# Transposing the last column block of the adjacency through a block-wise DMA load and a VectorE transpose, with the adjacency reloads paired into fewer DMAs

A Trainium2 kernel in raw Bass, reviewed for correctness before it was run.

## The reference

~~~python
import numpy as np
import jax
import jax.numpy as jnp
def _softmax(x, axis=-1):
    return jax.nn.softmax(x, axis=axis)
def _gelu(x):
    return jax.nn.gelu(x, approximate=True)
def _silu(x):
    return jax.nn.silu(x)
def _sigmoid(x):
    return jax.nn.sigmoid(x)
def _layernorm(x, axis=-1, eps=1e-05):
    m = jnp.mean(x, axis=axis, keepdims=True)
    v = jnp.var(x, axis=axis, keepdims=True)
    return (x - m) / jnp.sqrt(v + eps)
def _scatter_add(tgt, idx, src, axis=0):
    return tgt.at[idx].add(src)
def _segment_sum(src, seg, n):
    return jax.ops.segment_sum(src, seg, n)
kernel_name = 'mk_adj_preln_d1_adj_r2_6c73da'
def setup_inputs(seed: int=0):
    np.random.seed(seed)
    _w = jnp.asarray
    def _rec_inputs():
        import jax
        import jax.numpy as jnp
        _gk = jax.random.key(seed)
        x = -0.0005207 + 1.001 * jax.random.normal(jax.random.fold_in(_gk, 1), (16, 512, 128), jnp.float32)
        _a = jax.random.bernoulli(jax.random.fold_in(_gk, 2), 0.03125, (16, 512, 512))
        _a = jnp.logical_or(_a, jnp.swapaxes(_a, -1, -2))
        _a = jnp.logical_or(_a, jnp.eye(512, dtype=bool))
        _af = _a.astype(jnp.float32)
        _af = _af * jax.random.uniform(jax.random.fold_in(_gk, 3), (16, 512, 512), jnp.float32, 0.05, 1)
        adj = _af
        return (x, adj)
    x, adj = _rec_inputs()
    def _L0_gnn_setup():
        import jax, jax.numpy as jnp
        import numpy as np
        B, N, F = (8, 512, 128)
        OUT, REL = (128, 16)
        NADJ = 7
        key = jax.random.key(seed)
        k0, k1, k2, k3, k4 = jax.random.split(key, 5)
        features = jax.random.normal(k0, (B, N, F), dtype=jnp.float32)
        A1 = jax.random.uniform(k1, (B, N, N), dtype=jnp.float32)
        A2 = jax.random.uniform(k2, (B, N, N), dtype=jnp.float32)
        W = jax.random.normal(k3, (NADJ, F + REL, OUT), dtype=jnp.float32) * 0.05
        W_edges = jnp.ones((NADJ, REL), dtype=jnp.float32)
        b = jax.random.uniform(k4, (N, OUT), dtype=jnp.float32, minval=-0.05, maxval=0.05)
        return {'features': features, 'A1': A1, 'A2': A2, 'W': W, 'W_edges': W_edges, 'b': b}
    _L0_gnn_all = _L0_gnn_setup()
    _L0_gnn_in = {k: v for k, v in _L0_gnn_all.items() if k in ('W', 'W_edges', 'b')}
    del _L0_gnn_all
    return {'x': x, 'adj': adj, 'L0_gnn_W': _L0_gnn_in['W'], 'L0_gnn_W_edges': _L0_gnn_in['W_edges'], 'L0_gnn_b': _L0_gnn_in['b']}
def reference(x, adj, L0_gnn_W, L0_gnn_W_edges, L0_gnn_b):
    import jax
    import jax.numpy as jnp
    def _L0_gnn_ref(features, A1, A2, W, W_edges, b):
        import jax, jax.numpy as jnp
        import numpy as np
        B, N, F = (8, 512, 128)
        OUT, REL = (128, 16)
        NADJ = 7
        eye = jnp.zeros_like(A1) + jnp.eye(N, dtype=A1.dtype)
        shifted = jnp.roll(eye, 1, axis=0)
        A_fwd = [A1, A2, shifted]
        A_list = A_fwd + [jnp.swapaxes(a, 1, 2) for a in A_fwd]
        A_list.append(eye)
        A = jnp.stack(A_list, axis=0)
        HW = jnp.einsum('bnf,rfo->rbno', features, W[:, :F]) + jnp.einsum('rd,rdo->ro', W_edges, W[:, F:])[:, None, None, :]
        AHW = jnp.einsum('rbnm,rbmo->rbno', A, HW)
        out = jnp.max(AHW, axis=0) + b
        return out
    h = jnp.maximum(_layernorm(x, axis=-1), 0.0)
    x = x + _L0_gnn_ref(h, adj, adj, L0_gnn_W, L0_gnn_W_edges, L0_gnn_b)
    return x
_drawn_inputs = setup_inputs
def setup_inputs(seed=0):
    import zlib
    import numpy as np
    out = dict(_drawn_inputs(seed))
    spreads = {'L0_gnn_W_edges': (1.0, 0.2)}
    factors = {'L0_gnn_b': 8.0}
    for name, (base, spread) in spreads.items():
        noise = np.random.default_rng([zlib.crc32(name.encode()), seed]).standard_normal(out[name].shape)
        drawn = base * np.exp(spread * noise) if base else spread * noise
        out[name] = jnp.asarray(drawn.astype(out[name].dtype))
    for name, factor in factors.items():
        out[name] = (out[name] * factor).astype(out[name].dtype)
    return out
~~~

## The kernel before

This version passed the check below.

~~~python
from contextlib import ExitStack
import concourse.bass as bass
from concourse import mybir
def gnn_layer(nc, x, adj, W, W_edges, bias, out):
    fp32 = mybir.dt.float32
    fp32r = mybir.dt.float32r
    ALU = mybir.AluOpType
    ACT = mybir.ActivationFunctionType
    B, N, F = x.shape
    R, FE, O = W.shape
    REL = FE - F
    P = 128
    C = N // P
    EPS = 1e-5
    W_DVE = R // 2
    WARM = 8
    FWD, BWD, EYE = (0, 1), (3, 4), (2, 5, 6)
    ORDER = (*EYE, *FWD, *BWD)
    BANK = {EYE[0]: 0, EYE[1]: 1, FWD[0]: 2, FWD[1]: 0, BWD[0]: 2, BWD[1]: 0, EYE[2]: 1}
    SUMS_BANK = 1
    S = 2 * C
    Q = 32
    G = P // Q
    PAIRS = B // 2
    HALF = N // 2
    ctx = ExitStack()
    with ctx:
        def sb(name, shape, dt=fp32):
            return ctx.enter_context(nc.sbuf_tensor(name, shape, dt))
        def bank(name):
            return ctx.enter_context(nc.psum_tensor(name, [P, N], fp32))
        def sem(name):
            return ctx.enter_context(nc.semaphore(name))
        def pair(make, name, *args):
            return [make(f"{name}{q}", *args) for q in range(2)]
        ident = sb("ident", [P, P])
        minus_half, eps, minus_one = (sb(s, [P, C]) for s in ("minus_half", "eps", "minus_one"))
        w_sb = sb("w_sb", [P, R, O])
        w_hi = sb("w_hi", [P, R, O], fp32r)
        w_lo = sb("w_lo", [P, R, O], fp32r)
        we_sb = sb("we_sb", [R * REL, O])
        wedge = sb("wedge", [R * REL, 1])
        own_relation = sb("own_relation", [R * REL, R])
        wedge_cols = sb("wedge_cols", [R * REL, R])
        c_col = sb("c_col", [P, R])
        bias_sb = sb("bias_sb", [P, N])
        warm = sb("warm", [P, N], fp32r)
        a_sb = pair(sb, "a_sb", [P, C, N])
        a_hi = pair(sb, "a_hi", [P, C, N], fp32r)
        a_lo = pair(sb, "a_lo", [P, C, N], fp32r)
        at_hi = pair(sb, "at_hi", [P, C, N], fp32r)
        at_lo = pair(sb, "at_lo", [P, C, N], fp32r)
        x_sb = pair(sb, "x_sb", [P, C, F])
        xp_sb = sb("xp_sb", [P, N])
        xb_sb = pair(sb, "xb_sb", [P, N])
        h_sb = pair(sb, "h_sb", [P, C, F])
        h_hi = pair(sb, "h_hi", [P, C, F], fp32r)
        h_lo = pair(sb, "h_lo", [P, C, F], fp32r)
        ht_hi = pair(sb, "ht_hi", [P, N], fp32r)
        ht_lo = pair(sb, "ht_lo", [P, N], fp32r)
        stats = pair(sb, "stats", [P, C, 6])
        mean_var = pair(sb, "mean_var", [P, C, 2])
        var_eps = pair(sb, "var_eps", [P, C])
        neg_mean = pair(sb, "neg_mean", [P, C])
        rstd = pair(sb, "rstd", [P, C])
        shift = pair(sb, "shift", [P, C])
        sums = pair(sb, "sums", [P, 2, C])
        sum_rows = pair(sb, "sum_rows", [S, P])
        sum_all = pair(sb, "sum_all", [P, 2, N])
        fwd_hi = sb("fwd_hi", [P, N], fp32r)
        fwd_lo = sb("fwd_lo", [P, N], fp32r)
        bwd_hi = sb("bwd_hi", [P, N], fp32r)
        bwd_lo = sb("bwd_lo", [P, N], fp32r)
        best = pair(sb, "best", [P, N])
        turned = pair(sb, "turned", [P, N])
        o_sb = pair(sb, "o_sb", [P, N])
        at_ps = pair(bank, "at_ps")
        turn_ps = bank("turn_ps")
        fwd_ps = bank("fwd_ps")
        bwd_ps = bank("bwd_ps")
        rel_ps = [bank(f"rel_ps{i}") for i in range(3)]
        sums_dram = [nc.dram_tensor(f"sums_dram{q}", [S, P], fp32, kind="Internal").ap() for q in range(2)]
        def at_bank(b, i):
            return rel_ps[i] if isinstance(b, int) and b == 0 and i < 2 else at_ps[i % 2]
        w_loaded, we_loaded, wedge_loaded, bias_loaded = (
            sem(s) for s in ("w_loaded", "we_loaded", "wedge_loaded", "bias_loaded"))
        a_loaded = [[sem(f"a_loaded{q}_{j}") for j in range(C)] for q in range(2)]
        x_loaded, xp_loaded = pair(sem, "x_loaded"), sem("xp_loaded")
        out_stored = pair(sem, "out_stored")
        sums_stored, sums_spread = pair(sem, "sums_stored"), pair(sem, "sums_spread")
        ident_zeroed, ident_ready, consts_ready = sem("ident_zeroed"), sem("ident_ready"), sem("consts_ready")
        warm_zeroed = sem("warm_zeroed")
        own_relation_ready, wedge_cols_ready = sem("own_relation_ready"), sem("wedge_cols_ready")
        h0_ready, h0_hi_ready, h0_lo_ready = sem("h0_ready"), sem("h0_hi_ready"), sem("h0_lo_ready")
        c_multiplied, c_ready = sem("c_multiplied"), sem("c_ready")
        w_hi_ready, w_lo_ready = sem("w_hi_ready"), sem("w_lo_ready")
        bn_done, mean_var_ready, ve_ready, rstd_ready, shift_ready = (
            sem(s) for s in ("bn_done", "mean_var_ready", "ve_ready", "rstd_ready", "shift_ready"))
        h_ready, h_hi_ready, h_lo_ready = sem("h_ready"), sem("h_hi_ready"), sem("h_lo_ready")
        h_turned, ht_hi_ready, ht_lo_ready = sem("h_turned"), sem("ht_hi_ready"), sem("ht_lo_ready")
        a_hi_ready = [sem(f"a_hi_ready{j}") for j in range(C)]
        a_lo_ready = [sem(f"a_lo_ready{j}") for j in range(C)]
        a_turned = [sem(f"a_turned{i}") for i in range(C)]
        at_hi_ready = [sem(f"at_hi_ready{i}") for i in range(C)]
        at_lo_ready = [sem(f"at_lo_ready{i}") for i in range(C)]
        sums_turned, sum_rows_ready = sem("sums_turned"), sem("sum_rows_ready")
        xb_ready = sem("xb_ready")
        fwd_done, fwd_hi_ready, fwd_lo_ready = sem("fwd_done"), sem("fwd_hi_ready"), sem("fwd_lo_ready")
        bwd_done, bwd_hi_ready, bwd_lo_ready = sem("bwd_done"), sem("bwd_hi_ready"), sem("bwd_lo_ready")
        filled = {r: sem(f"filled{r}") for r in (*FWD, *BWD)}
        rel_done = [sem(f"rel_done{r}") for r in range(R)]
        joined = [sem(f"joined{r}") for r in range(R)]
        best_turned, out_ready = sem("best_turned"), sem("out_ready")
        half_filled, half_done, half_joined, half_stored = (
            sem(s) for s in ("half_filled", "half_done", "half_joined", "half_stored"))
        half_turned, half_out_ready = pair(sem, "half_turned"), pair(sem, "half_out_ready")
        def wait(eng, semaphore, count):
            if not isinstance(count, int) or count > 0:
                eng.wait_ge(semaphore, count)
        def after(k, q):
            return (k, 1) if q == 0 else (k + 1, 0)
        def before(k, q):
            return (k, 0) if q == 1 else (k - 1, 1)
        def is_batch(b, n):
            return isinstance(b, int) and b == n
        def rel_bank(b, r):
            return rel_ps[2] if isinstance(b, int) and b == 0 and r == EYE[1] else rel_ps[BANK[r]]
        def later_batches(eng, step):
            step(0, 1, 2)
            with eng.Fori(1, PAIRS - 1) as k:
                step(k, 0, 2)
                step(k, 1, 2)
            step(PAIRS - 1, 0, 1)
            step(PAIRS - 1, 1, 0)
        def by_blocks(nodes):
            return nodes.rearrange("(c n) (g f) -> g n c f", n=Q, f=Q)
        def store_half(queue, half, blocks):
            cols = slice(half * HALF, (half + 1) * HALF)
            queue.wait_ge(half_out_ready[half], 1)
            for g in blocks:
                queue.dma_start(by_blocks(out[B - 1, cols, :])[g],
                                o_sb[1][g * Q:(g + 1) * Q, cols].rearrange("n (c f) -> n c f", f=Q)
                                ).then_inc(half_stored, 16)
        block = ctx.enter_context(nc.Block())
        @block.sync
        def _(sp):
            def load_x(k, q):
                sp.dma_start(x_sb[q][:], x[2 * k + q, :, :].rearrange("(j p) f -> p j f", p=P)).then_inc(x_loaded[q], 16)
            def load_by_blocks(to, nodes, loaded):
                for g in range(G):
                    sp.dma_start(to[g * Q:(g + 1) * Q, :].rearrange("n (c f) -> n c f", f=Q),
                                 by_blocks(nodes)[g]).then_inc(loaded, 16)
            def store_by_blocks(nodes, held, stored):
                for g in range(G):
                    sp.dma_start(by_blocks(nodes)[g],
                                 held[g * Q:(g + 1) * Q, :].rearrange("n (c f) -> n c f", f=Q)).then_inc(stored, 16)
            def load_a(k, q, j):
                sp.dma_start(a_sb[q][:, j, :], adj[2 * k + q, j * P:(j + 1) * P, :]).then_inc(a_loaded[q][j], 16)
            def reload_x(k, q):
                sp.wait_ge(h_ready, 2 * k + q + 1)
                load_x(k + 1, q)
            def load_xp(k, q):
                wait(sp, xb_ready, 2 * k + q)
                load_by_blocks(xp_sb, x[2 * k + q, :, :], xp_loaded)
            def reload_a(k, q):
                b = 2 * k + q
                sp.wait_ge(a_turned[C - 1], b + 1)
                for j in range(C):
                    sp.wait_ge(a_lo_ready[j], b + 1)
                    load_a(k + 1, q, j)
            def spread_sums(k, q):
                b = 2 * k + q
                sp.wait_ge(sum_rows_ready, b + 1)
                sp.dma_start(sums_dram[q][:, :], sum_rows[q][:]).then_inc(sums_stored[q], 16)
                if is_batch(b, 0):
                    load_by_blocks(bias_sb, bias, bias_loaded)
                sp.wait_ge(sums_stored[q], 16 * (k + 1))
                sp.dma_start(sum_all[q][:].rearrange("p t n -> p (t n)"),
                             sums_dram[q].rearrange("s p -> (s p)").unsqueeze(0).to_broadcast([P, 2 * N])
                             ).then_inc(sums_spread[q], 16)
            def store(k, q):
                sp.wait_ge(out_ready, 2 * k + q + 1)
                store_by_blocks(out[2 * k + q, :, :], o_sb[q], out_stored[q])
            def step(k, q, more, stored=True):
                sums_first = is_batch(2 * k + q, 0) or is_batch(2 * k + q, B - 1)
                if sums_first:
                    spread_sums(k, q)
                if more:
                    reload_x(k, q)
                    reload_a(k, q)
                if stored:
                    store(k - 1, q)
                if not sums_first:
                    spread_sums(k, q)
                load_xp(k, q)
            load_x(0, 0)
            for j in range(C):
                load_a(0, 0, j)
            sp.wait_ge(a_loaded[0][0], 16)
            load_x(0, 1)
            sp.dma_start(w_sb[:], W[:, 0:F, :].rearrange("r f o -> f r o")).then_inc(w_loaded, 16)
            for j in range(C):
                load_a(0, 1, j)
            sp.dma_start(we_sb[:], W[:, F:FE, :]).then_inc(we_loaded, 16)
            with nc.allow_non_contiguous_dma(reason="a few hundred bytes, once"):
                sp.dma_start(wedge[:], W_edges.rearrange("r (d one) -> (r d) one", one=1)).then_inc(wedge_loaded, 16)
            step(0, 0, True, stored=False)
            step(0, 1, True, stored=False)
            with sp.Fori(1, PAIRS - 1) as k:
                step(k, 0, True)
                step(k, 1, True)
            step(PAIRS - 1, 0, False)
            step(PAIRS - 1, 1, False)
            store(PAIRS - 1, 0)
            for half in range(2):
                store_half(sp, half, range(0, G // 2))
            sp.wait_ge(out_stored[0], G * 16 * PAIRS)
            sp.wait_ge(out_stored[1], G * 16 * (PAIRS - 1))
            sp.wait_ge(half_stored, 2 * G * 16)
        @block.gpsimd
        def _(pool):
            def reciprocal_std(k, q):
                b = 2 * k + q
                pool.wait_ge(mean_var_ready, b + 1)
                wait(pool, h_ready, b - 1)
                pool.tensor_tensor(var_eps[q][:], mean_var[q][:, :, 1], eps[:], ALU.add)
                pool.tensor_tensor(neg_mean[q][:], mean_var[q][:, :, 0], minus_one[:], ALU.mult).then_inc(ve_ready, 1)
                pool.wait_ge(ve_ready, b + 1)
                pool.tensor_tensor(rstd[q][:], var_eps[q][:], minus_half[:], ALU.pow).then_inc(rstd_ready, 1)
                pool.wait_ge(rstd_ready, b + 1)
                pool.tensor_tensor(shift[q][:], neg_mean[q][:], rstd[q][:], ALU.mult).then_inc(shift_ready, 1)
            def split_a(k, q, j):
                b = 2 * k + q
                pool.wait_ge(a_hi_ready[j], b + 1)
                wait(pool, bwd_done, b - 1)
                pool.tensor_tensor(a_lo[q][:, j, :], a_sb[q][:, j, :], a_hi[q][:, j, :].bitcast(fp32),
                                   ALU.subtract).then_inc(a_lo_ready[j], 1)
            def split_h(k, q):
                b = 2 * k + q
                pool.wait_ge(h_hi_ready, b + 1)
                wait(pool, fwd_done, b - 1)
                wait(pool, bwd_done, b - 1)
                pool.tensor_tensor(h_lo[q][:], h_sb[q][:], h_hi[q][:].bitcast(fp32),
                                   ALU.subtract).then_inc(h_lo_ready, 1)
            def add_bias(k, q):
                b = 2 * k + q
                pool.wait_ge(xp_loaded, G * 16 * (b + 1))
                wait(pool, out_ready, b - 1)
                pool.tensor_tensor(xb_sb[q][:], xp_sb[:], bias_sb[:], ALU.add).then_inc(xb_ready, 1)
            def finish(k, q):
                b = 2 * k + q
                pool.wait_ge(best_turned, b + 1)
                pool.wait_ge(xb_ready, b + 1)
                wait(pool, out_stored[q], G * 16 * k)
                pool.tensor_tensor(o_sb[q][:], turned[q][:], xb_sb[q][:], ALU.add).then_inc(out_ready, 1)
            def first_step():
                ahead = (0, 1)
                split_a(0, 0, 2)
                split_a(0, 0, 3)
                reciprocal_std(*ahead)
                pool.wait_ge(w_hi_ready, 1)
                pool.tensor_tensor(w_lo[:, W_DVE:, :], w_sb[:, W_DVE:, :], w_hi[:, W_DVE:, :].bitcast(fp32),
                                   ALU.subtract).then_inc(w_lo_ready, 1)
            def step(k, q, left):
                if is_batch(2 * k + q, 1):
                    split_a(k, q, 0)
                    reciprocal_std(*after(k, q))
                    split_a(k, q, 1)
                    split_a(k, q, 2)
                    split_a(k, q, 3)
                    pool.wait_ge(bias_loaded, G * 16)
                else:
                    if left:
                        reciprocal_std(*after(k, q))
                    split_a(k, q, 2)
                    split_a(k, q, 3)
                    finish(k - 1, q)
                add_bias(*before(k, q))
                if left:
                    ahead = after(k, q)
                    split_h(*ahead)
                    split_a(*ahead, 0)
                    split_a(*ahead, 1)
            pool.memset(ident[:], 0.0).then_inc(ident_zeroed, 1)
            pool.memset(minus_half[:], -0.5)
            pool.memset(eps[:], EPS)
            pool.memset(minus_one[:], -1.0).then_inc(consts_ready, 1)
            pool.wait_ge(ident_zeroed, 1)
            pool.affine_select(out=ident[:], in_=ident[:], compare_op=ALU.not_equal, fill=1.0, base=0,
                               pattern=[[-1, P]], channel_multiplier=1).then_inc(ident_ready, 1)
            pool.wait_ge(consts_ready, 1)
            pool.wait_ge(ve_ready, 1)
            pool.tensor_tensor(rstd[0][:], var_eps[0][:], minus_half[:], ALU.pow).then_inc(rstd_ready, 1)
            first_step()
            later_batches(pool, step)
            add_bias(PAIRS - 1, 1)
            finish(PAIRS - 1, 0)
            pool.wait_ge(half_turned[0], 1)
            pool.wait_ge(xb_ready, B)
            pool.wait_ge(out_stored[1], G * 16 * (PAIRS - 1))
            pool.tensor_tensor(o_sb[1][:, 0:HALF], turned[1][:, 0:HALF], xb_sb[1][:, 0:HALF],
                               ALU.add).then_inc(half_out_ready[0], 1)
        @block.scalar
        def _(act):
            def round_a(k, q, j):
                b = 2 * k + q
                act.wait_ge(a_loaded[q][j], 16 * (k + 1))
                wait(act, bwd_done, b - 1)
                wait(act, sums_turned, b - 1)
                act.activation(a_hi[q][:, j, :], a_sb[q][:, j, :], ACT.Copy,
                               accum_out=sums[q][:, 0, j:j + 1]).then_inc(a_hi_ready[j], 1)
            def round_at(k, q, i):
                b = 2 * k + q
                act.wait_ge(a_turned[i], b + 1)
                wait(act, fwd_done, b - 1)
                wait(act, sums_turned, b - 1)
                act.activation(at_hi[q][:, i, :], at_bank(b, i)[:], ACT.Copy,
                               accum_out=sums[q][:, 1, i:i + 1]).then_inc(at_hi_ready[i], 1)
            def normalise(k, q):
                b = 2 * k + q
                act.wait_ge(x_loaded[q], 16 * (k + 1))
                act.wait_ge(shift_ready, b + 1)
                wait(act, h_lo_ready, b - 1)
                wait(act, h_turned, b - 1)
                for j in range(C):
                    last = act.activation(h_sb[q][:, j, :], x_sb[q][:, j, :], ACT.Relu,
                                          bias=shift[q][:, j:j + 1], scale=rstd[q][:, j:j + 1])
                last.then_inc(h_ready, 1)
            def round_ht(k, q):
                b = 2 * k + q
                act.wait_ge(h_turned, b + 1)
                wait(act, rel_done[EYE[-1]], b - 1)
                act.activation(ht_hi[q][:], turn_ps[:], ACT.Copy).then_inc(ht_hi_ready, 1)
            def round_fwd(k, q):
                b = 2 * k + q
                act.wait_ge(fwd_done, b + 1)
                wait(act, rel_done[FWD[-1]], b)
                act.activation(fwd_hi[:], fwd_ps[:], ACT.Copy).then_inc(fwd_hi_ready, 1)
            def round_bwd(k, q):
                b = 2 * k + q
                act.wait_ge(bwd_done, b + 1)
                wait(act, rel_done[BWD[-1]], b)
                act.activation(bwd_hi[:], bwd_ps[:], ACT.Copy).then_inc(bwd_hi_ready, 1)
            def take_sums(k, q, turned_ps=rel_ps[SUMS_BANK]):
                act.wait_ge(sums_turned, 2 * k + q + 1)
                wait(act, sums_stored[q], 16 * k)
                act.activation(sum_rows[q][:], turned_ps[0:S, 0:P], ACT.Copy).then_inc(sum_rows_ready, 1)
            def fill(k, q, r, to, after_it, cols=slice(0, N)):
                act.wait_ge(sums_spread[q], 16 * (k + 1))
                act.activation(to[:, cols], sum_all[q][:, 0 if r in FWD else 1, cols], ACT.Copy,
                               scale=c_col[:, r:r + 1]).then_inc(after_it, 1)
            def join_first(k, q):
                b = 2 * k + q
                r = ORDER[0]
                act.wait_ge(rel_done[r], b + 1)
                wait(act, best_turned, b - 1)
                act.activation(best[q][:], rel_bank(b, r)[:], ACT.Identity,
                               bias=c_col[:, r:r + 1]).then_inc(joined[r], 1)
            def first_step():
                ahead = (0, 1)
                act.wait_ge(w_loaded, 16)
                act.activation(w_hi[:], w_sb[:], ACT.Copy).then_inc(w_hi_ready, 1)
                take_sums(0, 0)
                round_at(*ahead, 0)
                round_at(*ahead, 1)
                normalise(*ahead)
                act.wait_ge(c_ready, 1)
                join_first(0, 0)
                round_fwd(0, 0)
                round_ht(*ahead)
                round_at(*ahead, 2)
                round_at(*ahead, 3)
                round_a(*ahead, 0)
                round_a(*ahead, 1)
            def step(k, q, left):
                b = 2 * k + q
                prev = before(k, q)
                second = is_batch(b, 1)
                if not second:
                    round_at(k, q, 2)
                    round_at(k, q, 3)
                if not left:
                    take_sums(k, q, at_ps[0])
                join_first(k, q)
                if second:
                    act.wait_ge(joined[EYE[1]], b)
                else:
                    act.wait_ge(joined[BWD[0]], b - 1)
                fill(*prev, FWD[0], rel_ps[BANK[FWD[0]]], filled[FWD[0]])
                if second:
                    round_a(k, q, 2)
                act.wait_ge(joined[EYE[0]], b + 1)
                fill(*prev, FWD[1], rel_ps[BANK[FWD[1]]], filled[FWD[1]])
                if second:
                    round_a(k, q, 3)
                    round_bwd(*prev)
                if left:
                    ahead = after(k, q)
                    normalise(*ahead)
                act.wait_ge(joined[FWD[0]], b)
                fill(*prev, BWD[0], rel_ps[BANK[BWD[0]]], filled[BWD[0]])
                if left:
                    round_at(*ahead, 0)
                    take_sums(k, q)
                else:
                    round_fwd(k, q)
                act.wait_ge(joined[FWD[1]], b)
                fill(*prev, BWD[1], rel_ps[BANK[BWD[1]]], filled[BWD[1]])
                if left:
                    round_at(*ahead, 1)
                    round_ht(*ahead)
                    round_fwd(k, q)
                    for j in range(C):
                        round_a(*ahead, j)
                    round_bwd(k, q)
            act.wait_ge(consts_ready, 1)
            act.activation(neg_mean[1][:], minus_one[:], ACT.Copy)
            def normalise_chunk(j):
                act.activation(h_sb[0][:, j, :], x_sb[0][:, j, :], ACT.Relu, bias=shift[0][:, j:j + 1],
                               scale=rstd[0][:, j:j + 1]).then_inc(h_ready if j == C - 1 else h0_ready, 1)
            round_a(0, 0, 0)
            round_a(0, 0, 1)
            act.wait_ge(x_loaded[0], 16)
            act.wait_ge(shift_ready, 1)
            for j in range(C):
                normalise_chunk(j)
            round_a(0, 0, 2)
            round_a(0, 0, 3)
            for i in range(C):
                round_at(0, 0, i)
            round_ht(0, 0)
            first_step()
            later_batches(act, step)
            k, q = PAIRS - 1, 1
            act.wait_ge(joined[BWD[0]], B - 1)
            fill(k, q, FWD[0], rel_ps[BANK[FWD[0]]], filled[FWD[0]])
            act.wait_ge(joined[BWD[1]], B - 1)
            fill(k, q, FWD[1], rel_ps[BANK[FWD[1]]], filled[FWD[1]])
            act.wait_ge(fwd_lo_ready, B)
            fill(k, q, BWD[0], fwd_ps, filled[BWD[0]])
            round_bwd(k, q)
            act.wait_ge(joined[EYE[2]], B)
            fill(k, q, BWD[1], rel_ps[BANK[EYE[2]]], half_filled, slice(0, HALF))
            act.wait_ge(bwd_lo_ready, B)
            fill(k, q, BWD[1], bwd_ps, filled[BWD[1]], slice(HALF, N))
            for half in range(2):
                store_half(act, half, range(G // 2, G))
        @block.vector
        def _(dve):
            def moments(k, q):
                dve.wait_ge(x_loaded[q], 16 * (k + 1))
                for j in range(C):
                    last = dve.bn_stats(stats[q][:, j, :], x_sb[q][:, j, :])
                last.then_inc(bn_done, 1)
            def mean_and_variance(q):
                for j in range(C):
                    last = dve.bn_aggr(mean_var[q][:, j, :], stats[q][:, j, :])
                last.then_inc(mean_var_ready, 1)
            def round_h(k, q):
                b = 2 * k + q
                dve.wait_ge(h_ready, b + 1)
                wait(dve, fwd_done, b - 1)
                wait(dve, bwd_done, b - 1)
                dve.tensor_copy(h_hi[q][:], h_sb[q][:]).then_inc(h_hi_ready, 1)
            def split_at(k, q, i):
                b = 2 * k + q
                dve.wait_ge(at_hi_ready[i], b + 1)
                wait(dve, fwd_done, b - 1)
                dve.tensor_tensor(at_lo[q][:, i, :], at_bank(b, i)[:], at_hi[q][:, i, :].bitcast(fp32),
                                  ALU.subtract).then_inc(at_lo_ready[i], 1)
            def split_ht(k, q):
                b = 2 * k + q
                dve.wait_ge(ht_hi_ready, b + 1)
                wait(dve, rel_done[EYE[-1]], b - 1)
                dve.tensor_tensor(ht_lo[q][:], turn_ps[:], ht_hi[q][:].bitcast(fp32),
                                  ALU.subtract).then_inc(ht_lo_ready, 1)
            def split_fwd(k, q):
                dve.wait_ge(fwd_hi_ready, 2 * k + q + 1)
                dve.tensor_tensor(fwd_lo[:], fwd_ps[:], fwd_hi[:].bitcast(fp32),
                                  ALU.subtract).then_inc(fwd_lo_ready, 1)
            def split_bwd(k, q):
                dve.wait_ge(bwd_hi_ready, 2 * k + q + 1)
                dve.tensor_tensor(bwd_lo[:], bwd_ps[:], bwd_hi[:].bitcast(fp32),
                                  ALU.subtract).then_inc(bwd_lo_ready, 1)
            def join(k, q, r, held=None):
                b = 2 * k + q
                held = rel_bank(b, r) if held is None else held
                dve.wait_ge(rel_done[r], b + 1)
                dve.wait_ge(joined[ORDER[ORDER.index(r) - 1]], b + 1)
                if r in EYE:
                    dve.scalar_tensor_tensor(out=best[q][:], in0=held[:], scalar=c_col[:, r:r + 1],
                                             in1=best[q][:], op0=ALU.add, op1=ALU.max).then_inc(joined[r], 1)
                else:
                    dve.tensor_tensor(best[q][:], held[:], best[q][:], ALU.max).then_inc(joined[r], 1)
            def turn_best(k, q):
                b = 2 * k + q
                dve.wait_ge(joined[ORDER[-1]], b + 1)
                wait(dve, out_ready, b - 1)
                dve.transpose(turned[q][:], best[q][:]).then_inc(best_turned, 1)
            def first_step():
                ahead = (0, 1)
                dve.wait_ge(w_hi_ready, 1)
                dve.tensor_tensor(w_lo[:, :W_DVE, :], w_sb[:, :W_DVE, :], w_hi[:, :W_DVE, :].bitcast(fp32),
                                  ALU.subtract).then_inc(w_lo_ready, 1)
                dve.wait_ge(own_relation_ready, 1)
                dve.wait_ge(wedge_loaded, 16)
                dve.tensor_tensor(wedge_cols[:], wedge[:].to_broadcast([R * REL, R]), own_relation[:],
                                  ALU.mult).then_inc(wedge_cols_ready, 1)
                split_at(*ahead, 0)
                split_at(*ahead, 1)
                dve.wait_ge(c_multiplied, 1)
                dve.tensor_copy(c_col[:], rel_ps[0][:, 0:R]).then_inc(c_ready, 1)
                round_h(*ahead)
                dve.wait_ge(h_hi_ready, 2)
                dve.tensor_tensor(h_lo[1][:], h_sb[1][:], h_hi[1][:].bitcast(fp32),
                                  ALU.subtract).then_inc(h_lo_ready, 1)
                split_fwd(0, 0)
                split_ht(*ahead)
                split_at(*ahead, 2)
                join(0, 0, EYE[1])
                join(0, 0, EYE[2])
                moments(1, 0)
                dve.wait_ge(bn_done, 3)
                mean_and_variance(0)
                split_at(*ahead, 3)
            def step(k, q, left):
                b = 2 * k + q
                prev = before(k, q)
                if not is_batch(b, 1):
                    split_at(k, q, 2)
                    split_at(k, q, 3)
                split_bwd(*prev)
                join(k, q, EYE[1])
                join(*prev, FWD[0])
                if left:
                    ahead = after(k, q)
                    round_h(*ahead)
                join(*prev, FWD[1])
                if left:
                    split_at(*ahead, 0)
                else:
                    split_fwd(k, q)
                if left > 1:
                    moments(k + 1, q)
                join(*prev, BWD[0])
                if left > 1:
                    dve.wait_ge(bn_done, b + 3)
                if left:
                    split_at(*ahead, 1)
                if left > 1:
                    mean_and_variance(q)
                if left:
                    split_fwd(k, q)
                join(*prev, BWD[1])
                if left:
                    split_ht(*ahead)
                else:
                    turn_best(*prev)
                join(k, q, EYE[2])
                if left:
                    turn_best(*prev)
            dve.memset(warm[:].bitcast(fp32), 0.0).then_inc(warm_zeroed, 1)
            dve.wait_ge(ident_ready, 1)
            dve.tensor_reduce(own_relation[:], ident[0:R * REL, 0:R * REL].rearrange("p (r d) -> p r d", d=REL),
                              mybir.AxisListType.X, ALU.add).then_inc(own_relation_ready, 1)
            moments(0, 0)
            dve.wait_ge(bn_done, 1)
            mean_and_variance(0)
            dve.wait_ge(mean_var_ready, 1)
            dve.wait_ge(consts_ready, 1)
            dve.tensor_tensor(var_eps[0][:], mean_var[0][:, :, 1], eps[:], ALU.add).then_inc(ve_ready, 1)
            def split_a(j):
                dve.wait_ge(a_hi_ready[j], 1)
                dve.tensor_tensor(a_lo[0][:, j, :], a_sb[0][:, j, :], a_hi[0][:, j, :].bitcast(fp32),
                                  ALU.subtract).then_inc(a_lo_ready[j], 1)
            def round_h_chunk(j):
                last = j == C - 1
                dve.wait_ge(h_ready if last else h0_ready, 1 if last else j + 1)
                dve.tensor_copy(h_hi[0][:, j, :], h_sb[0][:, j, :]).then_inc(h_hi_ready if last else h0_hi_ready, 1)
            def split_h_chunk(j):
                last = j == C - 1
                dve.wait_ge(h_hi_ready if last else h0_hi_ready, 1 if last else j + 1)
                dve.tensor_tensor(h_lo[0][:, j, :], h_sb[0][:, j, :], h_hi[0][:, j, :].bitcast(fp32),
                                  ALU.subtract).then_inc(h_lo_ready if last else h0_lo_ready, 1)
            split_a(0)
            dve.wait_ge(rstd_ready, 1)
            dve.scalar_tensor_tensor(out=shift[0][:], in0=mean_var[0][:, :, 0], scalar=-1.0, in1=rstd[0][:],
                                     op0=ALU.mult, op1=ALU.mult).then_inc(shift_ready, 1)
            split_a(1)
            for j in range(C):
                round_h_chunk(j)
                split_h_chunk(j)
            moments(0, 1)
            dve.wait_ge(bn_done, 2)
            mean_and_variance(1)
            for i in range(C):
                split_at(0, 0, i)
            split_ht(0, 0)
            first_step()
            later_batches(dve, step)
            k, q = PAIRS - 1, 1
            split_bwd(k, q)
            join(k, q, FWD[0])
            join(k, q, FWD[1])
            join(k, q, BWD[0], fwd_ps)
            dve.wait_ge(joined[BWD[0]], B)
            dve.wait_ge(out_ready, B - 2)
            for half, (held, done, count) in enumerate(((rel_ps[BANK[EYE[2]]], half_done, 1),
                                                        (bwd_ps, rel_done[BWD[1]], B))):
                cols = slice(half * HALF, (half + 1) * HALF)
                dve.wait_ge(done, count)
                dve.tensor_tensor(best[q][:, cols], held[:, cols], best[q][:, cols], ALU.max).then_inc(half_joined, 1)
                dve.wait_ge(half_joined, half + 1)
                dve.transpose(turned[q][:, cols], best[q][:, cols]).then_inc(half_turned[half], 1)
            cols = slice(HALF, N)
            dve.wait_ge(half_turned[1], 1)
            dve.wait_ge(xb_ready, B)
            dve.wait_ge(out_stored[1], G * 16 * (PAIRS - 1))
            dve.tensor_tensor(o_sb[q][:, cols], turned[q][:, cols], xb_sb[q][:, cols], ALU.add).then_inc(half_out_ready[1], 1)
        @block.tensor
        def _(pe):
            def turn_a(k, q, i):
                b = 2 * k + q
                if i == 0:
                    for j in range(C):
                        pe.wait_ge(a_loaded[q][j], 16 * (k + 1))
                if i >= 2:
                    pe.wait_ge(at_lo_ready[i - 2], b + 1)
                else:
                    pe.wait_ge(at_lo_ready[i + 2], b)
                for j in range(C):
                    last = pe.transpose(at_bank(b, i)[:, j * P:(j + 1) * P], a_sb[q][:, j, i * P:(i + 1) * P], ident[:])
                last.then_inc(a_turned[i], 1)
            def turn_h(k, q):
                b = 2 * k + q
                pe.wait_ge(h_ready, b + 1)
                wait(pe, ht_lo_ready, b)
                for j in range(C):
                    last = pe.transpose(turn_ps[:, j * P:(j + 1) * P], h_sb[q][:, j, :], ident[:])
                last.then_inc(h_turned, 1)
            def turn_sums(k, q, to=rel_ps[SUMS_BANK]):
                b = 2 * k + q
                pe.wait_ge(a_hi_ready[C - 1], b + 1)
                pe.wait_ge(at_hi_ready[C - 1], b + 1)
                if is_batch(b, 0):
                    pe.wait_ge(at_lo_ready[1], 1)
                pe.transpose(to[0:S, 0:P], sums[q][:].rearrange("p t c -> p (t c)"), ident[:]).then_inc(sums_turned, 1)
            def passes(out, w_hi_, w_lo_, m_hi, m_lo, start, stop, onto=False):
                pe.matmul(out, w_hi_, m_hi, start=start, stop=False, skip_group_check=onto)
                pe.matmul(out, w_hi_, m_lo, start=False, stop=False, skip_group_check=onto)
                return pe.matmul(out, w_lo_, m_hi, start=False, stop=stop, skip_group_check=onto)
            def bwd(k, q, j):
                b = 2 * k + q
                if isinstance(b, int) and b == 0 and j < C - 1:
                    pe.wait_ge(h0_hi_ready, j + 1)
                    pe.wait_ge(h0_lo_ready, j + 1)
                elif j == 0 or (isinstance(b, int) and b == 0):
                    pe.wait_ge(h_hi_ready, b + 1)
                    pe.wait_ge(h_lo_ready, b + 1)
                if j == 0:
                    wait(pe, bwd_lo_ready, b)
                pe.wait_ge(a_hi_ready[j], b + 1)
                pe.wait_ge(a_lo_ready[j], b + 1)
                last = passes(bwd_ps[:], h_hi[q][:, j, :], h_lo[q][:, j, :], a_hi[q][:, j, :], a_lo[q][:, j, :],
                              j == 0, j == C - 1)
                if j == C - 1:
                    last.then_inc(bwd_done, 1)
            def fwd(k, q, i):
                b = 2 * k + q
                if i == 0:
                    pe.wait_ge(h_hi_ready, b + 1)
                    pe.wait_ge(h_lo_ready, b + 1)
                    wait(pe, fwd_lo_ready, b)
                pe.wait_ge(at_hi_ready[i], b + 1)
                pe.wait_ge(at_lo_ready[i], b + 1)
                last = passes(fwd_ps[:], h_hi[q][:, i, :], h_lo[q][:, i, :], at_hi[q][:, i, :], at_lo[q][:, i, :],
                              i == 0, i == C - 1)
                if i == C - 1:
                    last.then_inc(fwd_done, 1)
            def eye(k, q, r):
                b = 2 * k + q
                if r == EYE[0]:
                    pe.wait_ge(ht_hi_ready, b + 1)
                    pe.wait_ge(ht_lo_ready, b + 1)
                    if is_batch(b, 1):
                        pe.wait_ge(joined[EYE[0]], 1)
                    else:
                        wait(pe, joined[BWD[1]], b - 1)
                elif r == EYE[1]:
                    wait(pe, joined[EYE[2]], b)
                else:
                    pe.wait_ge(sum_rows_ready, b + 1)
                    if not (isinstance(b, int) and b == 0):
                        pe.wait_ge(joined[EYE[1]], b + 1)
                passes(rel_bank(b, r)[:], w_hi[:, r, :], w_lo[:, r, :], ht_hi[q][:], ht_lo[q][:],
                       True, True).then_inc(rel_done[r], 1)
            def along(k, q, r, to=None):
                b = 2 * k + q
                to = rel_ps[BANK[r]] if to is None else to
                pe.wait_ge(filled[r], b + 1)
                if r in FWD:
                    hi, lo = fwd_hi, fwd_lo
                    pe.wait_ge(fwd_hi_ready, b + 1)
                    pe.wait_ge(fwd_lo_ready, b + 1)
                else:
                    hi, lo = bwd_hi, bwd_lo
                    pe.wait_ge(bwd_hi_ready, b + 1)
                    pe.wait_ge(bwd_lo_ready, b + 1)
                passes(to[:], w_hi[:, r, :], w_lo[:, r, :], hi[:], lo[:], False, True, onto=True).then_inc(rel_done[r], 1)
            def first_step():
                ahead = (0, 1)
                bwd(0, 0, 0)
                bwd(0, 0, 1)
                turn_h(0, 0)
                bwd(0, 0, 2)
                fwd(0, 0, 0)
                bwd(0, 0, 3)
                turn_sums(0, 0)
                turn_a(*ahead, 0)
                fwd(0, 0, 1)
                fwd(0, 0, 2)
                turn_a(*ahead, 1)
                fwd(0, 0, 3)
                pe.wait_ge(we_loaded, 16)
                pe.wait_ge(wedge_cols_ready, 1)
                pe.matmul(rel_ps[0][:, 0:R], we_sb[:], wedge_cols[:], start=True, stop=True).then_inc(c_multiplied, 1)
                pe.wait_ge(w_hi_ready, 1)
                pe.wait_ge(w_lo_ready, 2)
                pe.wait_ge(c_ready, 1)
                eye(0, 0, EYE[0])
                eye(0, 0, EYE[1])
                turn_h(*ahead)
                eye(0, 0, EYE[2])
                turn_a(*ahead, 2)
                turn_a(*ahead, 3)
            def step(k, q, left):
                b = 2 * k + q
                ahead, prev = after(k, q), before(k, q)
                fwd(k, q, 0)
                eye(k, q, EYE[0])
                fwd(k, q, 1)
                if not left:
                    pe.wait_ge(at_lo_ready[2], B)
                    turn_sums(k, q, at_ps[0])
                eye(k, q, EYE[1])
                fwd(k, q, 2)
                along(*prev, FWD[0])
                fwd(k, q, 3)
                along(*prev, FWD[1])
                if left:
                    turn_a(*ahead, 0)
                    turn_a(*ahead, 1)
                    turn_h(*ahead)
                    pe.wait_ge(joined[EYE[1]], b + 1)
                    turn_sums(k, q)
                bwd(k, q, 0)
                along(*prev, BWD[0])
                bwd(k, q, 1)
                along(*prev, BWD[1])
                bwd(k, q, 2)
                eye(k, q, EYE[2])
                bwd(k, q, 3)
                if left:
                    turn_a(*ahead, 2)
                    turn_a(*ahead, 3)
            pe.wait_ge(warm_zeroed, 1)
            for _ in range(WARM):
                pe.matmul(rel_ps[2][:], warm[:, 0:P], warm[:], start=True, stop=True)
            pe.wait_ge(ident_ready, 1)
            for j in range(C):
                pe.wait_ge(a_loaded[0][j], 16)
                for i in range(C):
                    last = pe.transpose(at_bank(0, i)[:, j * P:(j + 1) * P], a_sb[0][:, j, i * P:(i + 1) * P], ident[:])
                    if j == C - 1:
                        last.then_inc(a_turned[i], 1)
            first_step()
            later_batches(pe, step)
            k, q = PAIRS - 1, 1
            along(k, q, FWD[0])
            along(k, q, FWD[1])
            along(k, q, BWD[0], fwd_ps)
            r = BWD[1]
            for half, (to, ready, count, done) in enumerate(((rel_ps[BANK[EYE[2]]], half_filled, 1, half_done),
                                                             (bwd_ps, filled[r], B, rel_done[r]))):
                cols = slice(half * HALF, (half + 1) * HALF)
                pe.wait_ge(ready, count)
                passes(to[:, cols], w_hi[:, r, :], w_lo[:, r, :], bwd_hi[:, cols], bwd_lo[:, cols],
                       False, True, onto=True).then_inc(done, 1)
_INS = ["x", "adj", "L0_gnn_W", "L0_gnn_W_edges", "L0_gnn_b"]
def kernel(**inputs):
    import numpy as np
    import concourse.bacc as bacc
    from concourse import mybir
    from concourse.bass_utils import run_bass_kernel_spmd
    nc = bacc.Bacc("TRN2", target_bir_lowering=False, num_devices=1)
    arrays, args = {}, []
    for name in _INS:
        a = np.ascontiguousarray(inputs[name])
        arrays[f"in_{name}"] = a
        args.append(nc.dram_tensor(f"in_{name}", a.shape, mybir.dt.from_np(a.dtype), kind="ExternalInput").ap())
    out = nc.dram_tensor("out", inputs["x"].shape, mybir.dt.float32, kind="ExternalOutput").ap()
    gnn_layer(nc, *args, out)
    r = run_bass_kernel_spmd(nc, [arrays], core_ids=[0])
    return r.results[0]["out"]
~~~

## The change

The change takes a quarter of the adjacency transposes off TensorE. For every batch the last 128 columns of `adj` are loaded a second time into `a_blocks` in 32×32 block order, and one VectorE transpose turns them into `at_last`, which ScalarE rounds and VectorE splits just as they do the transposes left in PSUM. TensorE transposes only blocks 0 to 2, and the waits that guard `at_ps` are redrawn for that. The reloads of `a_sb` now bring two row chunks per DMA and signal on the odd chunk's semaphore.

~~~diff
--- before.py
+++ after.py
@@ -47,8 +47,10 @@
         warm = sb("warm", [P, N], fp32r)
         a_sb = pair(sb, "a_sb", [P, C, N])
         a_hi = pair(sb, "a_hi", [P, C, N], fp32r)
         a_lo = pair(sb, "a_lo", [P, C, N], fp32r)
+        a_blocks = sb("a_blocks", [P, N])
+        at_last = sb("at_last", [P, N])
         at_hi = pair(sb, "at_hi", [P, C, N], fp32r)
         at_lo = pair(sb, "at_lo", [P, C, N], fp32r)
         x_sb = pair(sb, "x_sb", [P, C, F])
         xp_sb = sb("xp_sb", [P, N])
@@ -79,14 +81,17 @@
         fwd_ps = bank("fwd_ps")
         bwd_ps = bank("bwd_ps")
         rel_ps = [bank(f"rel_ps{i}") for i in range(3)]
         sums_dram = [nc.dram_tensor(f"sums_dram{q}", [S, P], fp32, kind="Internal").ap() for q in range(2)]
-        def at_bank(b, i):
+        def at_from(b, i):
+            if i == C - 1:
+                return at_last
             return rel_ps[i] if isinstance(b, int) and b == 0 and i < 2 else at_ps[i % 2]
         w_loaded, we_loaded, wedge_loaded, bias_loaded = (
             sem(s) for s in ("w_loaded", "we_loaded", "wedge_loaded", "bias_loaded"))
         a_loaded = [[sem(f"a_loaded{q}_{j}") for j in range(C)] for q in range(2)]
         x_loaded, xp_loaded = pair(sem, "x_loaded"), sem("xp_loaded")
+        a_blocks_loaded = sem("a_blocks_loaded")
         out_stored = pair(sem, "out_stored")
         sums_stored, sums_spread = pair(sem, "sums_stored"), pair(sem, "sums_spread")
         ident_zeroed, ident_ready, consts_ready = sem("ident_zeroed"), sem("ident_ready"), sem("consts_ready")
         warm_zeroed = sem("warm_zeroed")
@@ -163,12 +168,19 @@
                 wait(sp, xb_ready, 2 * k + q)
                 load_by_blocks(xp_sb, x[2 * k + q, :, :], xp_loaded)
             def reload_a(k, q):
                 b = 2 * k + q
-                sp.wait_ge(a_turned[C - 1], b + 1)
-                for j in range(C):
-                    sp.wait_ge(a_lo_ready[j], b + 1)
-                    load_a(k + 1, q, j)
+                sp.wait_ge(a_turned[C - 2], b + 1)
+                for first in range(0, C, 2):
+                    sp.wait_ge(a_lo_ready[first], b + 1)
+                    sp.wait_ge(a_lo_ready[first + 1], b + 1)
+                    sp.dma_start(a_sb[q][:, first:first + 2, :],
+                                 adj[2 * k + 2 + q, first * P:(first + 2) * P, :].rearrange("(j p) m -> p j m", p=P)
+                                 ).then_inc(a_loaded[q][first + 1], 16)
+            def load_a_blocks(k, q):
+                b = 2 * k + q
+                wait(sp, a_turned[C - 1], b)
+                load_by_blocks(a_blocks, adj[b, :, (C - 1) * P:], a_blocks_loaded)
             def spread_sums(k, q):
                 b = 2 * k + q
                 sp.wait_ge(sum_rows_ready, b + 1)
                 sp.dma_start(sums_dram[q][:, :], sum_rows[q][:]).then_inc(sums_stored[q], 16)
@@ -192,16 +204,20 @@
                     store(k - 1, q)
                 if not sums_first:
                     spread_sums(k, q)
                 load_xp(k, q)
+                if more:
+                    load_a_blocks(k + 1, q)
             load_x(0, 0)
             for j in range(C):
                 load_a(0, 0, j)
+            load_a_blocks(0, 0)
             sp.wait_ge(a_loaded[0][0], 16)
             load_x(0, 1)
             sp.dma_start(w_sb[:], W[:, 0:F, :].rearrange("r f o -> f r o")).then_inc(w_loaded, 16)
             for j in range(C):
                 load_a(0, 1, j)
+            load_a_blocks(0, 1)
             sp.dma_start(we_sb[:], W[:, F:FE, :]).then_inc(we_loaded, 16)
             with nc.allow_non_contiguous_dma(reason="a few hundred bytes, once"):
                 sp.dma_start(wedge[:], W_edges.rearrange("r (d one) -> (r d) one", one=1)).then_inc(wedge_loaded, 16)
             step(0, 0, True, stored=False)
@@ -303,9 +319,9 @@
         @block.scalar
         def _(act):
             def round_a(k, q, j):
                 b = 2 * k + q
-                act.wait_ge(a_loaded[q][j], 16 * (k + 1))
+                act.wait_ge(a_loaded[q][j if isinstance(k, int) and k == 0 else j // 2 * 2 + 1], 16 * (k + 1))
                 wait(act, bwd_done, b - 1)
                 wait(act, sums_turned, b - 1)
                 act.activation(a_hi[q][:, j, :], a_sb[q][:, j, :], ACT.Copy,
                                accum_out=sums[q][:, 0, j:j + 1]).then_inc(a_hi_ready[j], 1)
@@ -313,9 +329,9 @@
                 b = 2 * k + q
                 act.wait_ge(a_turned[i], b + 1)
                 wait(act, fwd_done, b - 1)
                 wait(act, sums_turned, b - 1)
-                act.activation(at_hi[q][:, i, :], at_bank(b, i)[:], ACT.Copy,
+                act.activation(at_hi[q][:, i, :], at_from(b, i)[:], ACT.Copy,
                                accum_out=sums[q][:, 1, i:i + 1]).then_inc(at_hi_ready[i], 1)
             def normalise(k, q):
                 b = 2 * k + q
                 act.wait_ge(x_loaded[q], 16 * (k + 1))
@@ -455,8 +471,13 @@
             def mean_and_variance(q):
                 for j in range(C):
                     last = dve.bn_aggr(mean_var[q][:, j, :], stats[q][:, j, :])
                 last.then_inc(mean_var_ready, 1)
+            def turn_a_blocks(k, q):
+                b = 2 * k + q
+                dve.wait_ge(a_blocks_loaded, G * 16 * (b + 1))
+                wait(dve, at_lo_ready[C - 1], b)
+                dve.transpose(at_last[:], a_blocks[:]).then_inc(a_turned[C - 1], 1)
             def round_h(k, q):
                 b = 2 * k + q
                 dve.wait_ge(h_ready, b + 1)
                 wait(dve, fwd_done, b - 1)
@@ -465,9 +486,9 @@
             def split_at(k, q, i):
                 b = 2 * k + q
                 dve.wait_ge(at_hi_ready[i], b + 1)
                 wait(dve, fwd_done, b - 1)
-                dve.tensor_tensor(at_lo[q][:, i, :], at_bank(b, i)[:], at_hi[q][:, i, :].bitcast(fp32),
+                dve.tensor_tensor(at_lo[q][:, i, :], at_from(b, i)[:], at_hi[q][:, i, :].bitcast(fp32),
                                   ALU.subtract).then_inc(at_lo_ready[i], 1)
             def split_ht(k, q):
                 b = 2 * k + q
                 dve.wait_ge(ht_hi_ready, b + 1)
@@ -513,8 +534,9 @@
                 round_h(*ahead)
                 dve.wait_ge(h_hi_ready, 2)
                 dve.tensor_tensor(h_lo[1][:], h_sb[1][:], h_hi[1][:].bitcast(fp32),
                                   ALU.subtract).then_inc(h_lo_ready, 1)
+                turn_a_blocks(*ahead)
                 split_fwd(0, 0)
                 split_ht(*ahead)
                 split_at(*ahead, 2)
                 join(0, 0, EYE[1])
@@ -534,8 +556,9 @@
                 join(*prev, FWD[0])
                 if left:
                     ahead = after(k, q)
                     round_h(*ahead)
+                    turn_a_blocks(*ahead)
                 join(*prev, FWD[1])
                 if left:
                     split_at(*ahead, 0)
                 else:
@@ -589,8 +612,9 @@
             split_a(1)
             for j in range(C):
                 round_h_chunk(j)
                 split_h_chunk(j)
+            turn_a_blocks(0, 0)
             moments(0, 1)
             dve.wait_ge(bn_done, 2)
             mean_and_variance(1)
             for i in range(C):
@@ -621,16 +645,18 @@
         def _(pe):
             def turn_a(k, q, i):
                 b = 2 * k + q
                 if i == 0:
-                    for j in range(C):
+                    for j in range(C) if isinstance(k, int) and k == 0 else (1, 3):
                         pe.wait_ge(a_loaded[q][j], 16 * (k + 1))
-                if i >= 2:
-                    pe.wait_ge(at_lo_ready[i - 2], b + 1)
+                if i == 2:
+                    pe.wait_ge(at_lo_ready[0], b + 1)
+                elif i == 0:
+                    pe.wait_ge(at_lo_ready[2], b)
                 else:
-                    pe.wait_ge(at_lo_ready[i + 2], b)
+                    pe.wait_ge(at_lo_ready[1], b)
                 for j in range(C):
-                    last = pe.transpose(at_bank(b, i)[:, j * P:(j + 1) * P], a_sb[q][:, j, i * P:(i + 1) * P], ident[:])
+                    last = pe.transpose(at_from(b, i)[:, j * P:(j + 1) * P], a_sb[q][:, j, i * P:(i + 1) * P], ident[:])
                 last.then_inc(a_turned[i], 1)
             def turn_h(k, q):
                 b = 2 * k + q
                 pe.wait_ge(h_ready, b + 1)
@@ -731,9 +757,8 @@
                 eye(0, 0, EYE[1])
                 turn_h(*ahead)
                 eye(0, 0, EYE[2])
                 turn_a(*ahead, 2)
-                turn_a(*ahead, 3)
             def step(k, q, left):
                 b = 2 * k + q
                 ahead, prev = after(k, q), before(k, q)
                 fwd(k, q, 0)
@@ -761,17 +786,16 @@
                 eye(k, q, EYE[2])
                 bwd(k, q, 3)
                 if left:
                     turn_a(*ahead, 2)
-                    turn_a(*ahead, 3)
             pe.wait_ge(warm_zeroed, 1)
             for _ in range(WARM):
                 pe.matmul(rel_ps[2][:], warm[:, 0:P], warm[:], start=True, stop=True)
             pe.wait_ge(ident_ready, 1)
             for j in range(C):
                 pe.wait_ge(a_loaded[0][j], 16)
-                for i in range(C):
-                    last = pe.transpose(at_bank(0, i)[:, j * P:(j + 1) * P], a_sb[0][:, j, i * P:(i + 1) * P], ident[:])
+                for i in range(C - 1):
+                    last = pe.transpose(at_from(0, i)[:, j * P:(j + 1) * P], a_sb[0][:, j, i * P:(i + 1) * P], ident[:])
                     if j == C - 1:
                         last.then_inc(a_turned[i], 1)
             first_step()
             later_batches(pe, step)
~~~

## The check

The check is the build for the chip, then a run in the instruction-level simulator with its race detector on. The run must end, and the outputs must be finite and agree with the reference within bounds. The ways it can end:

A. it passes
B. a data race: two accesses to the same memory (SBUF, PSUM or DRAM) that nothing orders, a PSUM bank conflict among them
C. a semaphore race: a wait that different increments can meet, or an increment or clear that is not ordered with a wait and can change what the wait sees
D. deadlock or hang: instructions wait on each other for ever, whether the build finds the cycle, the simulator stops, or the run times out
E. NaN or inf turns up in an output or on the way
F. wrong values: finite, but they differ from the reference by more than the check allows
G. a read of memory that was never written or still holds another tile's data, or an access out of bounds
H. the build refuses the kernel: no space, an operand or instruction that the hardware rules do not allow, or a check of the builder such as low-precision accumulation
I. the chip stops the program with an error

## The review, before the run

**Layout.** `by_blocks` gives `a_blocks[32g+n, 32c+f] = adj[32c+n, 384+32g+f]`. VectorE transposes each 32×32 block in place, so `at_last[32g+f, 32c+n]` holds that element. Hence `at_last[p, m] = adj[m, 384+p]`, exactly what the removed i=3 transposes produced. All four g are loaded, so no byte of `a_blocks` stays unwritten. Shape and dtype match the existing `best` to `turned` transpose.

**`a_blocks` (one buffer).**
- The load of batch b waits `a_turned[C - 1]` ≥ b, so the transposes of batches 0..b-1 have read it.
- The reader waits `a_blocks_loaded` ≥ 64(b+1), the full total of four DMAs per batch. The next batch's increments cannot start before that transpose, so no other increment can meet the wait.
- Loads: two in the preamble and 14 in steps with `more`. Transposes: (0,0), (0,1), then one for each step with `left`. Both come to 16.

**`at_last` (one buffer).**
- Written by `turn_a_blocks(b)` after `at_lo_ready[C-1]` ≥ b. That split follows `at_hi_ready[3]`, so ScalarE's read is ordered too.
- In VectorE program order `split_at(k, q, 3)` precedes `turn_a_blocks(*ahead)` in every step. For batches 0 and 1 the splits sit in the prologue and `first_step`, also ahead of the next transpose.
- Readers wait `a_turned[3]` directly (ScalarE), or through `at_hi_ready[3]` (VectorE).

**`at_ps`.**
- Bank 0 now serves i=0 and i=2, and bank 1 serves i=1 only.
- `turn_a(b,0)` waits `at_lo_ready[2]` ≥ b, `turn_a(b,2)` waits `at_lo_ready[0]` ≥ b+1, and `turn_a(b,1)` waits `at_lo_ready[1]` ≥ b. Each names that bank's last reader.
- Batch 0 uses `rel_ps[0]`, `rel_ps[1]` and `at_ps[0]`. The old guard on `rel_ps[1]` in `turn_sums` remains.
- The last `turn_sums` into `at_ps[0]` still waits `at_lo_ready[2]` ≥ B.

**`a_sb` reload.**
- TensorE's last read is now i=2, and `a_turned[C - 2]` ≥ b+1 covers i=0 and i=1 by engine order. In the prologue i=2 at j=3 is also last.
- Both `a_lo_ready` waits cover the ScalarE and GpSimd (or VectorE) reads of the pair.
- `a_loaded[q][1]` and `[3]` reach 16(k+1); `[0]` and `[2]` stay at 16. `round_a` uses index `j` only when k is the integer 0, otherwise `j // 2 * 2 + 1`. `turn_a` waits on (1, 3) for all later k, including symbolic k and k=7.

**Deadlock, the place that deserves the least trust.** SP now blocks on VectorE.
- Preamble: `load_a_blocks(0, 1)` waits for `turn_a_blocks(0,0)` before `we_sb` and `wedge` are loaded. VectorE's work before that transpose needs only x, a, `ident`, the constants behind `consts_ready`, `rstd` and the h chunks. Its wait on `wedge_loaded` comes later, in `first_step`.
- `step(0,0)`: SP waits `a_turned[3]` ≥ 2, from VectorE's `first_step`. That needs `wedge`, `we_sb`, batch 1's a and x, and w, all already issued.
- Steady state: SP ends step b waiting for `turn_a_blocks(b+1)`, in VectorE's step b. That needs the block load from SP step b-1 and `join(*prev, FWD[0])`, whose fill needs `spread_sums(b-1)`, also from SP step b-1. It needs `h_ready` for b+1, whose x was loaded in SP step b-1. Nothing points forward.
- ScalarE's `round_at(b,3)` needs the transpose from VectorE's step b-1.

**Lost implied order.** ScalarE no longer learns TensorE's position from `a_turned[3]`, but `round_at(k, q, 2)` just before it still waits on TensorE's `a_turned[2]`, which follows `bwd(b-1, 3)`.

**Space and build.** 4 KiB per partition joins roughly 155 KiB, within the usable SBUF the Trainium skill's "SBUF — State Buffer" page states. Eight PSUM banks are used as before, with one more semaphore. The new DMA patterns have unit-step last dims of 128 B and 2 KiB. SP has more dynamic addresses per loop trip, a small build risk.

**Numerics.** The values are the same, moved by a copy and a transpose; the rounding, splitting and `accum_out` are unchanged.

A 88%, B 4%, C 1%, D 3%, E 0.5%, F 1.5%, G 0.5%, H 1.2%, I 0.3%

Forecast: A

## The result

The version passed the check.

## An earlier try

An earlier version of this change failed with a data race:

~~~text
RaceCondition: Single-core race (core 0)
WRITE(at_last) without proper synchronization with prior op READ(at_last) which is DVE instruction #58, but this WRITE is only synchronized with DVE instructions through #57.
Prior Instruction I-1094 : DVE TensorTensor wait:S[at_hi_ready3]>=2 out=[dt.float32r@at_lo1_set+1536:[[2048, 128], [1, 512]]] in=[dt.float32@at_last_set:[[512, 128], [1, 512]], dt.float32@at_hi1_set+1536:[[2048, 128], [1, 512]]] op=AluOpType.subtract  update:S[at_lo_ready3]++1
Current Instruction I-1109 : DVE StreamTranspose wait:S[at_hi_ready3]>=2 out=[dt.float32@at_last_set:[[512, 128], [1, 512]]] in=[dt.float32@a_blocks_set:[[512, 128], [1, 512]]]  update:S[a_turned3]++1
~~~

From that version to this one:

~~~diff
--- before.py
+++ after.py
@@ -475,7 +475,7 @@
             def turn_a_blocks(k, q):
                 b = 2 * k + q
                 dve.wait_ge(a_blocks_loaded, G * 16 * (b + 1))
-                wait(dve, at_hi_ready[C - 1], b)
+                wait(dve, at_lo_ready[C - 1], b)
                 dve.transpose(at_last[:], a_blocks[:]).then_inc(a_turned[C - 1], 1)
             def round_h(k, q):
                 b = 2 * k + q
@@ -652,10 +652,8 @@
                     pe.wait_ge(at_lo_ready[0], b + 1)
                 elif i == 0:
                     pe.wait_ge(at_lo_ready[2], b)
-                elif is_batch(b, 1):
+                else:
                     pe.wait_ge(at_lo_ready[1], b)
-                else:
-                    wait(pe, at_lo_ready[1], b)
                 for j in range(C):
                     last = pe.transpose(at_from(b, i)[:, j * P:(j + 1) * P], a_sb[q][:, j, i * P:(i + 1) * P], ident[:])
                 last.then_inc(a_turned[i], 1)
~~~

## Why

**`at_last`, one buffer, VectorE on both sides.** This was the riskiest place, and the earlier try decides it. `split_at(k, q, 3)` reads `at_last` and the next `turn_a_blocks` overwrites it, both on VectorE.

The tool's prior instruction waits `at_hi_ready3` ≥ 2 and uses `at_hi1`, so b+1 = 2 and it is batch 1's split, the last line of VectorE's `first_step`. The refused write waited `at_hi_ready3` ≥ 2, which was then b, so it is batch 2's transpose, in `step(0, 1)`.

The split comes first in program order, yet the detector still called it a race. `at_hi_ready[3]` shows that ScalarE has read `at_last`, not that the split has. The new line `wait(dve, at_lo_ready[C - 1], b)` waits for the split's own completion. That split waited for `at_hi_ready[3]`, so one wait covers both readers.

The code also explains "through #57". In `first_step`, `mean_and_variance(0)` stands directly before the split. `round_h(1, 0)` waits `h_ready` ≥ 3, which rests on `shift_ready` and so on `mean_var_ready`. That chain ends one instruction short of the split.

The first reuse, batch 1's transpose, was ordered by luck. VectorE waits `c_multiplied`, and TensorE issues that matmul after `fwd(0, 0, 3)`, which waits `at_lo_ready[3]` ≥ 1. In `step(0, 1)` the TensorE results VectorE has awaited by then all precede `fwd(0, 1, 3)`, so nothing similar helps.

**The other half of that diff.** Both old branches for i == 1 wait for `at_lo_ready[1]` ≥ b whenever b > 0, and `turn_a` is first called for batch 1. It changes no order.

**`a_blocks`.** Each batch adds 4 × 16 = 64, and the reader waits `G * 16 * (b + 1)`. The next load waits `wait(sp, a_turned[C - 1], b)`, so it starts after the previous transpose has read the buffer. Loads and transposes both number 16.

**Reload of `a_sb`.** `a_turned[C - 1]` now reports VectorE's work on `a_blocks` and says nothing of TensorE's reads of `a_sb`. The change to `a_turned[C - 2]` is therefore needed. With the old index the reload could have overtaken `turn_a(b, 2)`, which comes late in TensorE's step b-1 (not run).

**Paired loads.** From k = 1 only `a_loaded[q][1]` and `[3]` rise. Had `round_a` kept index `j`, its wait for 32 on `a_loaded[q][0]` would never be met and the run would hang (not run).

**SP against VectorE.** At the end of step b SP waits for `turn_a_blocks` of batch b+1, which VectorE reaches in its own step b. That transpose needs the block load, the x load and the sums SP issued in step b-1 or earlier, so no cycle closes.

**Values.** `a_blocks[32g+n, 32c+f]` becomes `at_last[32g+f, 32c+n]`, which is `adj[m, 384+p]` at row p, column m. The outputs agreed with the reference.

**Not settled.** The earlier report names one pair only. No run shows the kernel with just one of the two edits, and none shows whether the change saves time.

## On a chip

The pass leaves open whether a chip would corrupt data under the earlier ordering: the Trainium skill's "VectorE: DVE Perf Modes" page reports stale same-engine reads after writes, while this was a write after a read, which nothing shown measures. It also leaves speed open, because the block loads use 128-byte runs and the skill's "DMA: Bandwidth & Descriptors" page puts line rate at 512 bytes and above. No run shown checks the simulator's 32×32 fp32 transpose against the silicon.

## The review in hindsight

The forecast of A was right. The deciding step was "Written by `turn_a_blocks(b)` after `at_lo_ready[C-1]` ≥ b. That split follows `at_hi_ready[3]`, so ScalarE's read is ordered too." That names the semaphore which closes the race the earlier try hit, and it derives the second reader from the first.

There is one real weakness. The next bullet says that "In VectorE program order `split_at(k, q, 3)` precedes `turn_a_blocks(*ahead)`" without saying what this proves. It shows that VectorE's wait on its own semaphore can be met, so there is no self-deadlock. It does not order the read against the write, as the earlier report shows, and a reader could take it for a second proof of safety.

The checks of `a_turned[C - 2]` and of the odd-index `a_loaded` counts were worked through with the right lines. The text called deadlock between SP and VectorE the place that deserves the least trust, although the numbers gave a data race slightly more (4% against 3%); the deadlock argument held.

## What to carry to other kernels

When a single buffer is rewritten by the engine that also reads it last, wait on the completion of that last read; the earlier try had the right program order and was still reported as a race. Check whether the last reader itself waited for the earlier readers to complete, as the split does here through `at_hi_ready[3]`; if it did, its semaphore covers them too, while an earlier reader's semaphore does not by itself cover the later one. Check every reuse separately: in the earlier try the code orders the first reuse through another engine's wait, and the race was reported on the second.
